# A change to a kernel

A Trainium2 kernel in Tile for eight cores. Each change is traced through the code before it is run; then its result is given, and at the end why.

## The inputs

From the reference program:

~~~python
kernel_name = 'mk_macaron_d1_jaxref_r4_f7536b'
~~~

The reference program's inputs, by name, type and shape, before any split over the cores:

~~~text
L0_attn_x: bfloat16 [4, 1024, 256]
L0_attn_in_proj_w: bfloat16 [2176, 256]
L0_attn_conv_w: bfloat16 [1024, 1, 4]
L0_attn_conv_b: bfloat16 [1024]
L0_attn_A_param: bfloat16 [16, 64, 64]
L0_attn_ln_w: bfloat16 [1024]
L0_attn_ln_b: bfloat16 [1024]
L0_attn_out_proj_w: bfloat16 [256, 1024]
L0_ffn_router_weight: bfloat16 [16, 256]
L0_ffn_e_bias: bfloat16 [16]
L0_ffn_gate_w: bfloat16 [16, 128, 256]
L0_ffn_up_w: bfloat16 [16, 128, 256]
L0_ffn_down_w: bfloat16 [16, 256, 128]
L0_ffn_sh_gate_w: bfloat16 [256, 256]
L0_ffn_sh_up_w: bfloat16 [256, 256]
L0_ffn_sh_down_w: bfloat16 [256, 256]
~~~

## The kernel

This version passes the check below. Parts that the changes do not touch are left out, as marked.

~~~python
import contextlib
from itertools import chain
import concourse.bass as bass
import concourse.tile as tile
from concourse import mybir
from concourse.masks import make_identity
from concourse.replica_groups import get_cc_xor_peer_info
BF = mybir.dt.bfloat16
F32 = mybir.dt.float32
ALU = mybir.AluOpType
ACTF = mybir.ActivationFunctionType
AX = mybir.AxisListType
E = mybir.EngineType
ALL = [list(range(8))]
NE = 16
def run(gen, n=None):
    k = 0
    while n is None or k < n:
        try:
            next(gen)
        except StopIteration:
            return
        k += 1
class Side:
    def __init__(self, *gens):
        self.q = [[0.0, g] for g in gens]
        self.pe = self.vec = 0.0
    def step(self, c):
        start = max(c[0], self.vec)
        try:
            w = next(c[1])
        except StopIteration:
            self.q.remove(c)
            return
        self.vec = start + 0.12
        c[0] = start + 0.2 * (w if isinstance(w, (int, float)) else 1)
    def go(self, pe=None, vec=0.0):
        if pe is None:
            while self.q:
                self.step(min(self.q, key=lambda c: c[0]))
            return
        self.pe += pe
        self.vec += vec
        while self.q:
            c = min(self.q, key=lambda c: c[0])
            if max(c[0], self.vec) > self.pe:
                break
            self.step(c)
        self.pe = max(self.pe, self.vec - 1.5)
        self.vec = max(self.vec, self.pe - 1.5)
    def until(self, ready):
        while not ready() and self.q:
            self.step(min(self.q, key=lambda c: c[0]))
    def add(self, gen):
        self.q.append([max(self.vec, self.pe), gen])
def input_shard_spec():
    eight = (("core_a", "core_b", "hbm"), None, None)
    return {
        "L0_attn_x": (("core_a", "core_b"), "hbm", None),
        "L0_ffn_gate_w": eight,
        "L0_ffn_up_w": eight,
        "L0_ffn_down_w": eight,
    }
class K:
    def __init__(self, tc, ins, outs):
        self.tc, self.nc, self.ins, self.out = tc, tc.nc, ins, outs[0]
    def psum(self, tag, shape, dt=F32):
        return self.pp[tag].tile(shape, dt, name=tag, tag=tag)
    def constants(self):
        nc, cp = self.nc, self.cp
        self.nhalf = cp.tile([128, 4], F32, name="nhalf")
        nc.gpsimd.memset(self.nhalf[:], -0.5)
        self.ident = cp.tile([128, 128], BF, name="ident")
        make_identity(nc, self.ident[:])
    def constants2(self):
        nc, cp = self.nc, self.cp
        self.gthr = cp.tile([128, 2, 4, 4], F32, name="gthr")
# ... lines 78 to 81 left out
        for h in range(2):
            sco = cp.tile([128, 2, 20], F32, name=f"sco{h}")
            nc.gpsimd.memset(sco[:, :, 16:20], 2.5e-21)
            mk = cp.tile([128, 2, 20], F32, name=f"mk{h}")
            nc.gpsimd.memset(mk[:, :, 16:20], -1e30)
            tv = cp.tile([128, 2, 3, 4], F32, name=f"tv{h}")
            nc.gpsimd.memset(tv[:, :, 2, :], -1e30)
            self.rt.append((sco, mk, tv))
    def constants3(self):
        nc, cp = self.nc, self.cp
        self.tri = cp.tile([128, 128], BF, name="tri")
        nc.gpsimd.memset(self.tri[:], 1.0)
        nc.gpsimd.affine_select(out=self.tri[:], in_=self.tri[:], pattern=[[1, 128]], compare_op=ALU.is_ge,
                                fill=0.0, base=0, channel_multiplier=-1)
    def ln_half(self, x, h, xnT, off, xlT=None, light=False, done=None):
        nc, wp = self.nc, self.wp
        st = wp.tile([128, 2, 6], F32, name="st")
        mv = wp.tile([128, 2, 2], F32, name="mv")
        for k in range(2):
            nc.vector.bn_stats(st[:, k, :], x[:, 2 * h + k, :])
            yield
        for k in range(2):
            nc.vector.bn_aggr(mv[:, k, :], st[:, k, :])
        rs = wp.tile([128, 2], F32, name="rs")
        self.rstd(mv[:, :, 1], rs[:], 2)
        yield 6
        xn = wp.tile([128, 2, 256], BF, name="xn")
        for k in range(2):
            nc.vector.tensor_scalar(xn[:, k, :], x[:, 2 * h + k, :], mv[:, k, 0:1], rs[:, k : k + 1],
                                    op0=ALU.subtract, op1=ALU.mult)
        if xlT is not None:
            nb = wp.tile([128, 2], F32, name="nb")
            nc.vector.scalar_tensor_tensor(nb[:], mv[:, :, 0], -1.0, rs[:], op0=ALU.mult, op1=ALU.mult)
            xl = wp.tile([128, 2, 256], BF, name="xl")
            xf = wp.tile([128, 2, 256], F32, name="xf")
            for k in range(2):
                nc.scalar.activation(xf[:, k, :], x[:, 2 * h + k, :], ACTF.Identity, scale=rs[:, k : k + 1], bias=nb[:, k : k + 1])
        yield 4
        ps = self.psum("tp", [128, 2, 256], BF)
        for k in range(2):
            for a in range(2):
                nc.tensor.transpose(ps[:, a, k * 128 : (k + 1) * 128], xn[:, k, a * 128 : (a + 1) * 128], self.ident[:])
        yield 2
        nc.scalar.copy(xnT[:, :, off + h * 256 : off + h * 256 + 256], ps[:])
        if xlT is not None:
            (nc.gpsimd if light else nc.vector).tensor_tensor(xl[:, 0, :], xf[:, 0, :], xn[:, 0, :], op=ALU.subtract)
            nc.gpsimd.tensor_tensor(xl[:, 1, :], xf[:, 1, :], xn[:, 1, :], op=ALU.subtract)
            yield 5
            ps = self.psum("tp", [128, 2, 256], BF)
            for k in range(2):
                for a in range(2):
                    nc.tensor.transpose(ps[:, a, k * 128 : (k + 1) * 128], xl[:, k, a * 128 : (a + 1) * 128], self.ident[:])
            yield 2
            (nc.scalar.copy if light else nc.vector.tensor_copy)(xlT[:], ps[:])
        if done is not None:
            done.append(True)
        yield 2
    def rstd(self, var_ap, out, n):
        nc = self.nc
        nc.vector.tensor_scalar(out, var_ap, 1e-5, None, op0=ALU.add)
        nc.gpsimd.tensor_tensor(out, out, self.nhalf[:, 0:n], op=ALU.pow)
    def route(self, h, xh, xl, res):
        nc, wp = self.nc, self.wp
        ps = self.psum("tp", [128, 2, 16], F32)
        for i in range(2):
            t = slice(i * 128, (i + 1) * 128)
            for k, (src, a) in enumerate(((xh, 0), (xh, 1), (xl, 0), (xl, 1))):
                nc.tensor.matmul(ps[:, i, :], lhsT=src[:, a, t], rhs=self.rwT[:, a, :], start=(k == 0), stop=(k == 3))
        yield 2
        th = wp.tile([128, 2, 16], F32, name="th")
        nc.scalar.activation(th[:], ps[:], ACTF.Tanh, scale=0.5)
        yield 2
        sc = wp.tile([128, 2, 16], F32, name="sc")
# ... lines 155 to 157 left out
        mx = wp.tile([128, 16], F32, name="mx")
        pr = wp.tile([128, 16], F32, name="pr")
# ... lines 160 to 165 left out
        gs = wp.tile([128, 8], F32, name="gs")
        g2 = wp.tile([128, 8], F32, name="g2")
# ... lines 168 to 177 left out
        df = wp.tile([128, 2, 4, 4], F32, name="df")
# ... lines 179 to 183 left out
        cnt = wp.tile([128, 2, 4], F32, name="cnt")
        nc.vector.tensor_reduce(cnt[:], df[:], axis=AX.X, op=ALU.add)
        yield
        mr = wp.tile([128, 2, 20], F32, name="mr")
        ws = wp.tile([128, 2, 20], F32, name="ws")
        sm = wp.tile([128, 2], F32, name="sm")
        wb = wp.tile([128, 2, 16], BF, name="wb")
# ... lines 191 to 215 left out
        wT = wp.tile([16, 256], BF, name="wT")
        nc.vector.tensor_copy(wT[:], pt[:])
        yield
        wB = wp.tile([128, 16, 256], BF, name="wB")
        wd = self.dp.tile([16, 256], BF, name="wd")
        nc.sync.dma_start(out=wd[:, :], in_=wT[:])
        for e in range(0, 16, 4):
            nc.sync.dma_start(out=wB[:, e : e + 4, :].rearrange("p e t -> p (e t)"),
                              in_=wd[e : e + 4, :].rearrange("e t -> (e t)").unsqueeze(0).to_broadcast([128, 1024]))
        res.append(wB)
        yield
    def load_weights(self, x0, xv):
        nc, ins, cp, sp = self.nc, self.ins, self.cp, self.stage
        ipw = ins["L0_attn_in_proj_w"]
        self.own = [sp.tile([128, 6, 128], BF, name=f"own{e}") for e in range(2)]
        self.sh_nat = sp.tile([128, 2, 4, 128], BF, name="sh_nat")
        self.shd = sp.tile([128, 2, 256], BF, name="shd")
        self.rw_nat = sp.tile([16, 256], BF, name="rw_nat")
        self.eb = cp.tile([128, 16], BF, name="eb")
        self.ap_nat = cp.tile([64, 1], BF, name="ap_nat")
        def own(e):
            nc.sync.dma_start(out=self.own[e][:, 0:2, :], in_=ins["L0_ffn_gate_w"][e, :, :].rearrange("i (a h) -> i a h", a=2))
            nc.sync.dma_start(out=self.own[e][:, 2:4, :], in_=ins["L0_ffn_up_w"][e, :, :].rearrange("i (a h) -> i a h", a=2))
            nc.sync.dma_start(out=self.own[e][:, 4:6, :], in_=ins["L0_ffn_down_w"][e, :, :].rearrange("(b p) i -> p b i", p=128))
# ... lines 240 to 250 left out
        self.ip_own = sp.tile([128, 2, 256], BF, name="ip_own")
        for w in range(2):
            nc.sync.dma_start(out=self.ip_own[:, w, :], in_=ipw[w * 1024 : (w + 1) * 1024, :].rearrange("(p j) h -> p j h", j=8)[:, bass.ds(pid, 1), :])
        self.ip16 = sp.tile([128, 256], BF, name="ip16")
        nc.sync.dma_start(out=self.ip16[:], in_=ipw[2048:2176, :])
        self.cw = cp.tile([128, 8, 4], BF, name="cw")
        nc.sync.dma_start(out=self.cw[:], in_=ins["L0_attn_conv_w"][:, :, :].rearrange("(p j) o k -> p j (o k)", j=8))
        self.cdiag = cp.tile([128, 8, 4, 128], BF, name="cdiag")
        self.cb = cp.tile([128, 8], BF, name="cb")
        nc.sync.dma_start(out=self.cb[:], in_=ins["L0_attn_conv_b"][:].rearrange("(p j) -> p j", j=8))
        self.lnw8 = cp.tile([128, 8], BF, name="lnw8")
        nc.sync.dma_start(out=self.lnw8[:], in_=ins["L0_attn_ln_w"][:].rearrange("(p j) -> p j", j=8))
        self.lnb8 = cp.tile([128, 8], BF, name="lnb8")
        nc.sync.dma_start(out=self.lnb8[:], in_=ins["L0_attn_ln_b"][:].rearrange("(p j) -> p j", j=8))
        self.ow_nat = cp.tile([128, 2, 1024], BF, name="ow_nat")
        nc.sync.dma_start(out=self.ow_nat[:], in_=ins["L0_attn_out_proj_w"][:, :].rearrange("(j p) c -> p j c", p=128))
        self.apw = cp.tile([128, 512], BF, name="apw")
        nc.sync.dma_start(out=self.apw[:], in_=ins["L0_attn_A_param"][:, :, :].rearrange("a b n -> (a b) n").rearrange("(p j) n -> p (j n)", j=8))
        self.ap0 = sp.tile([128, 64], BF, name="ap0")
        nc.sync.dma_start(out=self.ap0[:], in_=ins["L0_attn_A_param"][0, 0:1, :].to_broadcast([128, 64]))
        self.wall = [cp.tile([128, 8, 768], BF, name=f"wall{e}") for e in range(2)]
        self.ipT = cp.tile([128, 8, 512], BF, name="ipT")
        self.ipT16 = cp.tile([128, 2, 128], BF, name="ipT16")
        self.wsh = cp.tile([128, 2, 768], BF, name="wsh")
        self.mine = [sp.tile([128, 768], BF, name=f"mine{e}") for e in range(2)]
        self.mine_ip = sp.tile([128, 512], BF, name="mine_ip")
        self.rwT = cp.tile([128, 2, 16], BF, name="rwT")
    def expert(self, q):
        if q == 8:
            return [self.wsh[:, j, :] for j in range(2)]
        return [self.wall[q // 4][:, 2 * (q % 4) + j, :] for j in range(2)]
    def six(self, blocks):
        ps = self.psum("tp", [128, 6, 128], BF)
        for k in range(6):
            self.nc.tensor.transpose(ps[:, k, :], blocks[k], self.ident[:])
        return ps[:].rearrange("p k f -> p (k f)")
    def prep_own(self, e):
        nc = self.nc
        ps = self.six([self.own[e][:, k, :] for k in range(6)])
        nc.vector.tensor_copy(self.mine[e][:, 0:448], ps[:, 0:448])
        nc.scalar.copy(self.mine[e][:, 448:768], ps[:, 448:768])
        self.cw1.remote_dma_broadcast_einops(self.wall[e][:], self.mine[e][:], remote_sem=self.cw1.sems[e], repeat="R p f -> S p R f")
    def prep_ip(self):
        nc = self.nc
        ps = self.psum("tp", [128, 6, 128], BF)
# ... lines 296 to 300 left out
        yield
        nc.scalar.copy(self.mine_ip[:], ps[:, 0:4, :].rearrange("p k f -> p (k f)"))
        nc.vector.tensor_copy(self.ipT16[:], ps[:, 4:6, :])
        self.cw1.remote_dma_broadcast_einops(self.ipT[:], self.mine_ip[:], remote_sem=self.cw1.sems[2], repeat="R p f -> S p R f")
        yield
    def take(self, e):
        dst = self.ipT if e == 2 else self.wall[e]
        self.cw1.wait_inc(self.cw1.sems[e], 16, acquire=[dst[:]])
    def prep_router(self):
        nc = self.nc
        self.ebh = self.cp.tile([128, 2, 16], F32, name="ebh")
        nc.vector.tensor_scalar(self.ebh[:], self.eb[:].unsqueeze(1).to_broadcast([128, 2, 16]), 0.5, None, op0=ALU.add)
        ps = self.psum("tp", [128, 2, 16], BF)
        for a in range(2):
            nc.tensor.transpose(ps[:, a, :], self.rw_nat[:, a * 128 : (a + 1) * 128], self.ident[0:16, 0:16])
        nc.vector.tensor_copy(self.rwT[:], ps[:])
    def prep_shared(self):
        nc = self.nc
        yield 22
        for j in range(2):
            ps = self.six([self.sh_nat[:, j, k, :] for k in range(4)] + [self.shd[:, b, j * 128 : (j + 1) * 128] for b in range(2)])
            yield
            nc.vector.tensor_copy(self.wsh[:, j, 0:512], ps[:, 0:512])
            nc.scalar.mul(self.wsh[:, j, 512:768], ps[:, 512:768], 0.5)
            yield 2
        self.shared_ready = True
    def prep_pool(self):
        nc, cp, sp = self.nc, self.cp, self.stage
        self.cbf = cp.tile([128, 8], F32, name="cbf")
        self.owT = cp.tile([128, 8, 258], BF, name="owT")
        self.lnwf = cp.tile([128, 8], F32, name="lnwf")
        nc.gpsimd.memset(self.owT[:, :, 256:258], 1.0)
        nc.gpsimd.tensor_copy(self.cbf[:], self.cb[:])
        nc.gpsimd.tensor_copy(self.lnwf[:], self.lnw8[:])
    def prep_taps(self, js):
        nc = self.nc
        for j in js:
            nc.gpsimd.tensor_tensor(self.cdiag[:, j, :, :], self.ident[:].unsqueeze(1).to_broadcast([128, 4, 128]),
                                    self.cw[:, j, :].unsqueeze(2).to_broadcast([128, 4, 128]), op=ALU.mult)
    def prep_ssm(self):
        nc, cp, sp = self.nc, self.cp, self.stage
        self.bterm = cp.tile([128, 256], F32, name="bterm")
        owr = cp.tile([128, 8, 256], BF, name="owr")
        Sb = cp.tile([128, 256], F32, name="Sb")
        for q in range(4):
            ps = self.psum("tp", [128, 2, 256], BF)
            for jj in range(2):
                j = q * 2 + jj
                for o in range(2):
                    nc.tensor.transpose(ps[:, jj, o * 128 : (o + 1) * 128],
                                        self.ow_nat[:, o, :].rearrange("p (c j) -> p j c", j=8)[:, j, :], self.ident[:])
            yield 2
            nc.scalar.copy(owr[:, q * 2 : q * 2 + 2, :], ps[:])
            yield 3
        ps = self.psum("tp", [128, 2, 256], F32)
        for w, src in ((0, self.lnw8), (1, self.lnb8)):
            for j in range(8):
                nc.tensor.matmul(ps[:, w, :], lhsT=src[:, j : j + 1].to_broadcast([128, 128]), rhs=owr[:, j, :],
                                 start=(j == 0), stop=(j == 7))
            yield 4
        nc.scalar.activation(Sb[:], ps[:, 0, :], ACTF.Copy, scale=1.0 / 1024)
        nc.scalar.copy(self.bterm[:], ps[:, 1, :])
        yield
        for j in range(8):
            nc.vector.scalar_tensor_tensor(self.owT[:, j, 0:256], owr[:, j, :], self.lnwf[:, j : j + 1], Sb[:], op0=ALU.mult, op1=ALU.subtract)
            yield 2
    def power_exponents(self):
        nc, sp = self.nc, self.stage
        self.io = sp.tile([64, 1024], F32, name="io")
        nc.gpsimd.iota(self.io[:, 0:512], pattern=[[1, 512]], base=1, channel_multiplier=0, allow_small_or_imprecise_dtypes=True)
        nc.gpsimd.iota(self.io[:, 512:1024], pattern=[[-1, 512]], base=511, channel_multiplier=0, allow_small_or_imprecise_dtypes=True)
        self.iom = sp.tile([64, 256], F32, name="iom")
        nc.gpsimd.iota(self.iom[:, 0:128], pattern=[[-1, 128]], base=64, channel_multiplier=0, allow_small_or_imprecise_dtypes=True)
        nc.gpsimd.iota(self.iom[:, 128:256], pattern=[[1, 128]], base=-64, channel_multiplier=0, allow_small_or_imprecise_dtypes=True)
    def prep_powers(self):
        nc, cp = self.nc, self.cp
        a = cp.tile([64, 1], F32, name="a_dec")
        na = cp.tile([64, 1], F32, name="na_dec")
        ac = cp.tile([64, 1], F32, name="ac")
        nc.vector.tensor_scalar(ac[:], self.ap_nat[:], 0.225, None, op0=ALU.min)
        nc.scalar.activation(a[:], ac[:], ACTF.Exp)
        nc.scalar.mul(na[:], a[:], -1.0)
        self.pw = cp.tile([64, 1024], F32, name="pw")
        self.pm = cp.tile([64, 256], F32, name="pm")
        nc.scalar.activation(self.pm[:], self.iom[:], ACTF.Exp, scale=na[:])
        yield
        nc.scalar.activation(self.pw[:], self.io[:], ACTF.Exp, scale=na[:])
    def ffn(self, xh, ready, wres, res, lag, share=False, last=False, order=None):
        nc, hp = self.nc, self.hp
        if not ready:
            self.side.until(lambda: ready)
        acc = None if last else self.psum("acc", [128, 2, 256])
        res.append(acc)
        gate, val, hs = {}, {}, {}
        def up(q):
            if q == 8 and not self.shared_ready:
                self.side.until(lambda: self.shared_ready)
            g = self.psum("gu", [128, 2, 256])
            u = self.psum("gu", [128, 2, 256])
            wt = self.expert(q)
            for o, dst in ((0, g), (256, u)):
                for j in range(2):
                    for a in range(2):
                        nc.tensor.matmul(dst[:, j, :], lhsT=wt[j][:, o + a * 128 : o + a * 128 + 128], rhs=xh[:, a, :], start=(a == 0), stop=(a == 1))
            sg = hp.tile([128, 2, 256], BF, name="sg")
            nc.scalar.activation(sg[:], g[:], ACTF.Silu)
            gate[q], val[q] = sg, u
        def mult(q):
            h = hp.tile([128, 2, 256], BF, name="h", tag="h", bufs=18)
            nc.vector.tensor_tensor(h[:], gate.pop(q)[:], val.pop(q)[:], op=ALU.mult)
            hs[q] = h
        def weigh(q):
            if q < 8:
                self.side.until(lambda: wres)
                (nc.gpsimd if share and q % 2 else nc.vector).tensor_tensor(hs[q][:], hs[q][:], wres[0][:, 2 * q : 2 * q + 2, :], op=ALU.mult)
        def down(q, n, tiles=(0, 1)):
            h = hs[q]
            wt = self.expert(q)
            for j in range(2):
                for i in tiles:
                    nc.tensor.matmul(acc[:, i, :], lhsT=h[:, j, i * 128 : (i + 1) * 128], rhs=wt[j][:, 512:768],
                                     start=(n == 0 and i == 0 and j == 0), stop=(n == 8 and j == 1), skip_group_check=True)
        order = order or [8] + list(range(8))
        for n in range(9 + lag):
            if n < 9:
                up(order[n])
                yield n, 1.05, 0.0
            if 1 <= n <= 9:
                mult(order[n - 1])
                yield n, 0.0, 0.6
            if n >= lag and not last:
                down(order[n - lag], n - lag)
            if lag - 1 <= n < 8 + lag:
                weigh(order[n - lag + 1])
            yield n, 0.53 if n >= lag else 0.0, 0.33 if n >= lag - 1 else 0.0
        if last:
            acc = [self.psum("acc", [128, 256]) for _ in range(2)]
            res[0] = acc
            for i in range(2):
                for n in range(9):
                    for j in range(2):
                        nc.tensor.matmul(acc[i][:], lhsT=hs[order[n]][:, j, i * 128 : (i + 1) * 128], rhs=self.expert(order[n])[j][:, 512:768],
                                         start=(n == 0 and j == 0), stop=(n == 8 and j == 1))
                yield 100 + i, 1.0, 0.0
    def decay_flag(self):
        nc, cp, sp = self.nc, self.cp, self.stage
        E = mybir.EngineType
        ne = sp.tile([128, 8, 64], F32, name="ne")
        big = sp.tile([128, 65], BF, name="big")
        fl = sp.tile([128, 1], BF, name="fl")
        one = sp.tile([128, 1], BF, name="one")
        fi = cp.tile([1, 1], mybir.dt.int32, name="fi")
        apv = self.apw[:].rearrange("p (j n) -> p j n", j=8)
        nc.gpsimd.memset(one[:], 1.0)
        nc.gpsimd.tensor_tensor(ne[:], apv, self.ap0[:].unsqueeze(1).to_broadcast([128, 8, 64]), op=ALU.subtract)
        nc.gpsimd.tensor_tensor(ne[:], ne[:], ne[:], op=ALU.mult)
        nv = ne[:].rearrange("p j n -> p (j n)")
        for w in (256, 128, 64, 32, 16, 8, 4, 2, 1):
            nc.gpsimd.tensor_tensor(nv[:, 0:w], nv[:, 0:w], nv[:, w : 2 * w], op=ALU.add)
        yield
        nc.vector.tensor_scalar(big[:, 0:64], self.ap0[:], 0.22, None, op0=ALU.is_gt)
        nc.vector.tensor_scalar(big[:, 64:65], nv[:, 0:1], 0.0, None, op0=ALU.not_equal)
        yield
        nc.vector.tensor_reduce(fl[:], big[:], axis=AX.X, op=ALU.max)
        yield 6
        ps = self.psum("tp", [1, 1], F32)
        nc.tensor.matmul(ps[:], lhsT=fl[:], rhs=one[:], start=True, stop=True)
        yield 2
        nc.vector.tensor_copy(fi[:], ps[:])
        yield 4
        self.flag = nc.values_load(fi[0:1, 0:1], engines=[E.Pool, E.SP], min_val=0, max_val=128)
        yield
    def scan_setup(self):
        flat = lambda t: t[:].rearrange("p a b -> p (a b)")
        jn = lambda ap: ap.rearrange("p (j n) -> p j n", j=8)
        nt = lambda ap: ap.rearrange("p (n t) -> p n t", n=64)
        f = flat(self.ow_nat).bitcast(F32)
        self.sA, self.sS = jn(f[:, 0:512]), jn(f[:, 512:1024])
        self.sM = self.yg[:, :, 256:384].bitcast(F32)
        self.sE = jn(flat(self.x0).bitcast(F32)[:, 0:512])
        self.sF = jn(flat(self.lo0))
        self.sB, self.sC = nt(flat(self.xc)[:, 0:4096]), nt(self.cdiag[:].rearrange("p j k c -> p (j k c)"))
        self.bcd = self.dp.tile([64, 1024], BF, name="bcd", tag="bcd", bufs=1)
        self.std = self.dp.tile([64, 1024], BF, name="std", tag="std", bufs=1)
    def scan_step(self, t):
        nc = self.nc
        nc.gpsimd.tensor_tensor(self.sM, self.sx[:, :, t : t + 1].to_broadcast([128, 8, 64]),
                                self.sB[:, :, t % 64].unsqueeze(1).to_broadcast([128, 8, 64]), op=ALU.mult)
        nc.gpsimd.tensor_tensor(self.sS, self.sS, self.sA, op=ALU.mult)
        nc.gpsimd.tensor_tensor(self.sS, self.sS, self.sM, op=ALU.add)
    def scan_load(self, dst, w, t):
        self.nc.sync.dma_start(out=dst, in_=self.bcd[:, 512 * w + t : 512 * w + t + 64].unsqueeze(0).to_broadcast([128, 64, 64]))
    def scan_state(self):
        nc = self.nc
        nc.sync.dma_start(out=self.bcd[:, :], in_=self.bcr[0:64, :, :].rearrange("n w t -> n (w t)"))
        nc.gpsimd.memset(self.sM, 2.718281828459045)
        nc.gpsimd.tensor_scalar(self.sE, self.apw[:].rearrange("p (j n) -> p j n", j=8), 5.0, None, op0=ALU.min)
        nc.gpsimd.tensor_tensor(self.sA, self.sM, self.sE, op=ALU.pow)
        nc.gpsimd.tensor_scalar(self.sE, self.sA, -1.0, None, op0=ALU.mult)
        nc.gpsimd.tensor_tensor(self.sA, self.sM, self.sE, op=ALU.pow)
        nc.gpsimd.memset(self.sS, 0.0)
        for t in range(512):
            if t % 64 == 0:
                self.scan_load(self.sB, 0, t)
            self.scan_step(t)
        nc.gpsimd.tensor_copy(self.sF, self.sS)
        nc.sync.dma_start(out=self.std[:, :].rearrange("n (a f) -> (n a) f", a=2), in_=self.sF.rearrange("p j n -> p (j n)"))
        nc.sync.dma_start(out=self.st_out[:], in_=self.std[:, :])
    def scan_outputs(self):
        nc = self.nc
        nc.sync.dma_start(out=self.std[:, :], in_=self.st_in[:])
        nc.sync.dma_start(out=self.sF.rearrange("p j n -> p (j n)"), in_=self.std[:, :].rearrange("n (a f) -> (n a) f", a=2))
        nc.gpsimd.tensor_copy(self.sS, self.sF)
        for t in range(512):
            if t % 64 == 0:
                self.scan_load(self.sB, 0, t)
                self.scan_load(self.sC, 1, t)
            self.scan_step(t)
            nc.gpsimd.tensor_tensor(self.sM, self.sS, self.sC[:, :, t % 64].unsqueeze(1).to_broadcast([128, 8, 64]), op=ALU.mult)
            for w in (32, 16, 8, 4, 2, 1):
                nc.gpsimd.tensor_tensor(self.sM[:, :, 0:w], self.sM[:, :, 0:w], self.sM[:, :, w : 2 * w], op=ALU.add)
            dst = self.yg if t < 256 else self.sz
            nc.gpsimd.tensor_tensor(dst[:, :, t : t + 1], self.sz[:, :, t : t + 1], self.sM[:, :, 0:1], op=ALU.mult)
        nc.gpsimd.tensor_tensor(self.y2[:, :, 0:256], self.yg[:, :, 0:256], self.yg[:, :, 0:256], op=ALU.mult)
        nc.gpsimd.memset(self.Cx[:], 0.0)
        nc.gpsimd.memset(self.sxT[:], 1.0)
        nc.gpsimd.memset(self.G[:], 0.0)
        nc.gpsimd.memset(self.G[0:1, 0, :], 1.0)
    def ssm_tiles(self):
        lt = self.late
        self.xc = lt.tile([128, 8, 516], BF, name="xc")
        self.sx = lt.tile([128, 8, 512], BF, name="sx")
        self.sxT = lt.tile([128, 4, 8, 128], BF, name="sxT")
        self.sz = lt.tile([128, 8, 512], BF, name="sz")
        self.bcr = self.xnT
        self.Bmid = lt.tile([64, 4, 128], BF, name="Bmid")
        self.Bend = lt.tile([64, 4, 128], BF, name="Bend")
        self.Bw = lt.tile([64, 512], BF, name="Bw")
        self.Cmid = lt.tile([64, 4, 128], BF, name="Cmid")
        self.Cx = lt.tile([64, 4, 4, 128], BF, name="Cx")
        self.BwT = lt.tile([128, 4, 64], BF, name="BwT")
        self.st_out = lt.tile([64, 1024], BF, name="st_out")
        self.G = lt.tile([128, 4, 512], BF, name="G")
        self.yg = lt.tile([128, 8, 512], BF, name="yg")
        self.y2 = self.xc
    def proj_x(self, xnT, h):
        nc = self.nc
        t = slice(4 + 256 * h, 260 + 256 * h)
        for q in range(4):
            p = self.psum("gu", [128, 2, 256])
            for j in range(2):
                for a in range(2):
                    nc.tensor.matmul(p[:, j, :], lhsT=self.ipT[:, 2 * q + j, a * 128 : a * 128 + 128], rhs=xnT[:, a, t], start=(a == 0), stop=(a == 1))
            if h == 0 and q % 2:
                nc.vector.tensor_copy(self.xc[:, 2 * q : 2 * q + 2, t], p[:])
            else:
                nc.scalar.copy(self.xc[:, 2 * q : 2 * q + 2, t], p[:])
            yield
    def proj_z(self, xnT, h):
        nc = self.nc
        t = slice(4 + 256 * h, 260 + 256 * h)
        for q in range(4):
            p = self.psum("gu", [128, 2, 256])
            for j in range(2):
                for a in range(2):
                    nc.tensor.matmul(p[:, j, :], lhsT=self.ipT[:, 2 * q + j, 256 + a * 128 : 384 + a * 128], rhs=xnT[:, a, t], start=(a == 0), stop=(a == 1))
            nc.scalar.activation(self.sz[:, 2 * q : 2 * q + 2, 256 * h : 256 * h + 256], p[:], ACTF.Silu)
            yield
    def proj_bc(self, xnT, h):
        nc = self.nc
        t = slice(4 + 256 * h, 260 + 256 * h)
        p = self.psum("gu", [64, 2, 256])
        for w in range(2):
            for a in range(2):
                nc.tensor.matmul(p[:, w, :], lhsT=self.ipT16[:, a, 64 * w : 64 * w + 64], rhs=xnT[:, a, t], start=(a == 0), stop=(a == 1))
        yield
        nc.scalar.copy(self.bcr[0:64, :, 256 * h : 256 * h + 256], p[:])
        bv = p[:, 0, :].rearrange("n (i t) -> n i t", i=2)
        cv = p[:, 1, :].rearrange("n (i t) -> n i t", i=2)
        i2 = slice(2 * h, 2 * h + 2)
        bc = lambda ap: ap.unsqueeze(1).to_broadcast([64, 2, 128])
        nc.vector.tensor_tensor(self.Bw[:, 256 * h : 256 * h + 256], p[:, 0, :], self.pw[:, 512 + 256 * h : 768 + 256 * h], op=ALU.mult)
        yield
        nc.vector.tensor_tensor(self.Bmid[:, i2, :], bv, bc(self.pm[:, 0:128]), op=ALU.mult)
        yield
        nc.vector.tensor_tensor(self.Bend[:, i2, :], bv, bc(self.pw[:, 896:1024]), op=ALU.mult)
        yield
        nc.vector.tensor_tensor(self.Cmid[:, i2, :], cv, bc(self.pm[:, 128:256]), op=ALU.mult)
        yield
        for d in range(2 * h + 2):
            lo = max(d, 2 * h)
            n = 2 * h + 2 - lo
            nc.vector.tensor_tensor(self.Cx[:, d, lo : lo + n, :], cv[:, lo - 2 * h : 2, :],
                                    self.pw[:, d * 128 : (d + 1) * 128].unsqueeze(1).to_broadcast([64, n, 128]), op=ALU.mult)
            yield
    def conv(self, xnT):
        nc = self.nc
        ph = self.psum("tp", [128, 8, 4], F32)
        for j in range(8):
            for a in range(2):
                nc.tensor.matmul(ph[:, j, :], lhsT=self.ipT[:, j, a * 128 : a * 128 + 128], rhs=xnT[:, a, 0:4], start=(a == 0), stop=(a == 1))
        nc.vector.tensor_copy(self.xc[:, :, 0:4], ph[:])
        def back(q):
            pt = self.psum("tp", [128, 4, 2, 128], BF)
            for i in range(4):
                for j in range(2):
                    nc.tensor.transpose(pt[:, i, j, :], self.sx[:, 2 * q + j, i * 128 : (i + 1) * 128], self.ident[:])
            nc.vector.tensor_copy(self.sxT[:, :, 2 * q : 2 * q + 2, :], pt[:])
        for j in range(8):
            p = self.psum("gu", [128, 512])
            for k in range(4):
                nc.tensor.matmul(p[:], lhsT=self.cdiag[:, j, k, :], rhs=self.xc[:, j, 1 + k : 513 + k], start=(k == 0), stop=(k == 3))
            nc.scalar.activation(self.sx[:, j, :], p[:], ACTF.Silu, bias=self.cbf[:, j : j + 1])
            if j >= 3 and j % 2:
                back((j - 3) // 2)
            yield
        pt = self.psum("tp", [128, 4, 64], BF)
        for i in range(4):
            nc.tensor.transpose(pt[:, i, :], self.Bw[:, i * 128 : (i + 1) * 128], self.ident[0:64, 0:64])
        nc.vector.tensor_copy(self.BwT[:], pt[:])
        back(3)
    def state(self):
        nc = self.nc
        for q in range(2):
            ps = self.psum("acc", [64, 512])
            for i in range(4):
                nc.tensor.matmul(ps[:], lhsT=self.BwT[:, i, :], rhs=self.sxT[:, i, q * 4 : q * 4 + 4, :].rearrange("p j c -> p (j c)"),
                                 start=(i == 0), stop=(i == 3))
            nc.vector.tensor_copy(self.st_out[:, q * 512 : (q + 1) * 512], ps[:])
    def gmat(self):
        nc, G = self.nc, self.G
        for j in range(4):
            pg = self.psum("gu", [128, 512])
            o = j * 128
            nc.tensor.matmul(pg[0:64, o : o + 64], lhsT=self.Bmid[:, j, 0:64], rhs=self.Cmid[:, j, 0:64], start=True, stop=True, skip_group_check=True)
            nc.tensor.matmul(pg[:, o + 64 : o + 128], lhsT=self.Bmid[:, j, :], rhs=self.Cmid[:, j, 64:128], start=True, stop=True, skip_group_check=True)
            for i in range(j + 1, 4):
                nc.tensor.matmul(pg[:, i * 128 : (i + 1) * 128], lhsT=self.Bend[:, j, :], rhs=self.Cx[:, i - j - 1, i, :], start=True, stop=True, skip_group_check=True)
            nc.vector.tensor_tensor(G[0:64, j, o : o + 64], pg[0:64, o : o + 64], self.tri[0:64, 0:64], op=ALU.mult)
            nc.vector.tensor_tensor(G[:, j, o + 64 : o + 128], pg[:, o + 64 : o + 128], self.tri[:, 64:128], op=ALU.mult)
            if j < 3:
                nc.scalar.copy(G[:, j, o + 128 : 512], pg[:, o + 128 : 512])
    def y_part(self, h, qs):
        nc = self.nc
        t0 = 256 * h
        for q in qs:
            p = self.psum("gu", [128, 2, 256])
            for jj in range(2):
                j = 2 * q + jj
                for s in range(2 * h + 2):
                    lo = max(s * 128, t0)
                    nc.tensor.matmul(p[:, jj, lo - t0 : 256], lhsT=self.sxT[:, s, j, :], rhs=self.G[:, s, lo : t0 + 256],
                                     start=(s == 0), stop=False, skip_group_check=True)
                for k in range(2):
                    i = 2 * h + k
                    nc.tensor.matmul(p[:, jj, k * 128 : (k + 1) * 128], lhsT=self.st_in[:, j * 128 : (j + 1) * 128], rhs=self.Cx[:, i, i, :],
                                     start=False, stop=(k == 1), skip_group_check=True)
            yield 1.6, 0.0
            j2 = slice(2 * q, 2 * q + 2)
            nc.vector.tensor_tensor(self.yg[:, j2, t0 : t0 + 256], self.sz[:, j2, t0 : t0 + 256], p[:], op=ALU.mult)
            nc.scalar.activation(self.y2[:, j2, t0 : t0 + 256], self.yg[:, j2, t0 : t0 + 256], ACTF.Square)
            yield 0.0, 0.6
    def y_out(self, h, po, q):
        nc = self.nc
        t0 = 256 * h
        for k in range(2):
            t = slice(t0 + k * 128, t0 + (k + 1) * 128)
            for j in (2 * q, 2 * q + 1):
                nc.tensor.matmul(po[k][:, 0:257], lhsT=self.yg[:, j, t], rhs=self.owT[:, j, 0:257],
                                 start=(j == 0), stop=False, skip_group_check=True)
    def y_squares(self, h, po):
        nc = self.nc
        t0 = 256 * h
        for k in range(2):
            t = slice(t0 + k * 128, t0 + (k + 1) * 128)
            for j in range(8):
                nc.tensor.matmul(po[k][:, 257:258], lhsT=self.y2[:, j, t], rhs=self.owT[:, j, 256:257],
                                 start=False, stop=(j == 7), skip_group_check=True)
    def y_norm(self, h, po, x1b, x2):
        nc, wp = self.nc, self.wp
        ss = wp.tile([128, 2, 2], F32, name="ss")
        for k in range(2):
            nc.vector.tensor_scalar(ss[:, k, :], po[k][:, 256:258], 1.0 / 1024, None, op0=ALU.mult)
        yield
        v = wp.tile([128, 2], F32, name="v_ssm")
        nc.vector.tensor_tensor(v[:], ss[:, :, 0], ss[:, :, 0], op=ALU.mult)
        yield
        nc.vector.tensor_tensor(v[:], ss[:, :, 1], v[:], op=ALU.subtract)
        rs = wp.tile([128, 2], F32, name="rs_ssm")
        self.rstd(v[:], rs[:], 2)
        yield 6
        for k in range(2):
            i = 2 * h + k
            nc.vector.scalar_tensor_tensor(x2[:, i, :], po[k][:, 0:256], rs[:, k : k + 1], x1b[:, i, :], op0=ALU.mult, op1=ALU.add)
            yield
    def exchange(self, k, dst, src):
        tc, cc = self.tc, self.cc
        recv = cc.sems[k]
        for arm in tc.SwitchCoreId([mybir.EngineType.Pool], n=128):
            peer = get_cc_xor_peer_info(arm.logical, 1)
            n = bin(peer.peer_dma_mask).count("1")
            if arm.logical % 2 == 0:
                cc.remote_dma(dst[:], src[:], remote_sem=recv, pid=peer.peer_pid, routing_id=peer.peer_routing_id,
                              dma_engine_mask=peer.peer_dma_mask)
            else:
                cc.wait_entry_barrier(synchronizes=[dst[:]])
                cc.wait_inc(recv, n, acquire=[dst[:]])
    def gather(self, k, i, xo):
# ... lines 709 to 717 left out
        for arm in tc.SwitchCoreId([mybir.EngineType.Pool], n=128):
            r = arm.logical % 8
            if r == 0:
                cc.wait_entry_barrier(synchronizes=[dst[:]])
                cc.wait_inc(recv, total, acquire=[dst[:]])
            else:
                peer = get_cc_xor_peer_info(arm.logical, r)
                cc.remote_dma(dst[:, r, :, :], xo[:], remote_sem=recv, pid=peer.peer_pid,
# ... lines 726 to 730 left out
    def run(self):
        tc, nc, ins = self.tc, self.nc, self.ins
        with contextlib.ExitStack() as es:
            self.cp = es.enter_context(tc.sbuf_pool(name="cp", bufs=1))
            self.wp = es.enter_context(tc.sbuf_pool(name="wp", bufs=2))
            self.hp = es.enter_context(tc.sbuf_pool(name="hp", bufs=3))
            self.dp = es.enter_context(tc.tile_pool(name="dp", bufs=2, space=bass.MemoryType.DRAM))
            ses = contextlib.ExitStack()
            self.stage = ses.enter_context(tc.sbuf_pool(name="stage", bufs=1))
            self.pp = {
                "gu": es.enter_context(tc.psum_pool(name="gu", bufs=4)),
                "acc": es.enter_context(tc.psum_pool(name="acc", bufs=2)),
                "tp": es.enter_context(tc.psum_pool(name="tp", bufs=2)),
            }
            cp = self.cp
            x0 = cp.tile([128, 4, 256], BF, name="x0")
            self.st_in = cp.tile([64, 1024], BF, name="st_in")
            self.halo = cp.tile([128, 2, 4], BF, name="halo")
            self.every = {i: cp.tile([128, 8, n, 256], BF, name=f"every{i}") for i, n in ((0, 2), (2, 1), (3, 1))}
            xv = ins["L0_attn_x"][0, :, :].rearrange("(i p) h -> p i h", p=128)
            ces = contextlib.ExitStack()
            with tc.manual_schedule(engines={E.PE, E.DVE, E.Activation, E.Pool, E.SP}):
                self.load_weights(x0, xv)
                self.constants()
                self.body(es, ses, ces, x0)
                ces.close()
    def body(self, es, ses, ces, x0):
        tc, nc, cp = self.tc, self.nc, self.cp
        xnT = cp.tile([128, 2, 512], BF, name="xnT")
        self.xnT, self.x0 = xnT, x0
        xnT2 = cp.tile([128, 2, 516], BF, name="xnT2")
        xnT3 = cp.tile([128, 2, 512], BF, name="xnT3")
        self.xnT3 = xnT3
        x1 = cp.tile([128, 4, 256], F32, name="x1")
        x1b = x1
        x2 = cp.tile([128, 4, 256], F32, name="x2")
        hsend = cp.tile([128, 2, 4], BF, name="hsend")
        hv = lambda t, h: t[:, :, 256 * h : 256 * h + 256]
        i2 = lambda h: slice(2 * h, 2 * h + 2)
        lo = {h: cp.tile([128, 2, 256], BF, name=f"xlT{h}") for h in (1, 0)}
        self.lo0 = lo[0]
        wB = {h: [] for h in range(4)}
        acc = {h: [] for h in range(4)}
        c1 = contextlib.ExitStack()
        self.cw1 = c1.enter_context(tc.collective(replica_groups=ALL, sems=3, shared_outs=[self.wall[0][:], self.wall[1][:], self.ipT[:]]))
        self.shared_ready = False
        rdA, rd3 = [], []
        self.power_exponents()
        self.prep_own(0)
        lnB = self.ln_half(x0, 1, xnT, 0, lo[1])
        run(lnB, 3)
        powers = self.prep_powers()
        run(powers, 1)
        run(lnB, 1)
        self.prep_own(1)
        run(lnB, 2)
        run(powers)
        self.constants2()
        self.prep_router()
        run(lnB)
        ffnB = self.ffn(hv(xnT, 1), [True], wB[0], acc[0], 9, order=[0, 1, 2, 3, 8, 4, 5, 6, 7])
        ffnA = self.ffn(hv(xnT, 0), rdA, wB[1], acc[1], 9)
        def half_a():
            yield 8
            yield from self.ln_half(x0, 0, xnT, 0, lo[0], done=rdA)
            yield from self.route(0, hv(xnT, 0), lo[0], wB[1])
        self.side = side = Side(self.route(1, hv(xnT, 1), lo[1], wB[0]), self.prep_shared(), half_a())
        side.go(1.5)
        self.take(0)
        flag = self.decay_flag()
        def pool_work():
            yield 20
            self.take(1)
            yield 4
            self.prep_taps(range(0, 2))
            yield 4
            yield from self.prep_ip()
            run(flag, 1)
            self.prep_taps(range(2, 5))
            self.prep_pool()
            nc.gpsimd.memset(self.st_in[:].bitcast(F32), 0.0)
            nc.gpsimd.memset(self.halo[:], 0.0)
            for t in self.every.values():
                nc.gpsimd.memset(t[:].bitcast(F32), 0.0)
            self.constants3()
            self.prep_taps(range(5, 8))
            self.take(2)
            c1.close()
            self.cc = ces.enter_context(tc.collective(replica_groups=ALL, sems=5,
                                        shared_outs=[self.halo[:], self.st_in[:]] + [t[:] for t in self.every.values()]))
            yield
        side.add(pool_work())
        for n, pe, vec in ffnB:
            side.go(pe, vec)
            if n >= 9:
                for _ in range(3):
                    n, pe, vec = next(ffnA)
                    side.go(pe, vec)
        side.go()
        def after_b():
            nc.vector.tensor_tensor(x1[:, 2:4, :], x0[:, 2:4, :], acc[0][0][:], op=ALU.add)
            yield 4
            yield from self.ln_half(x1, 1, xnT2, 4)
            nc.vector.tensor_copy(hsend[:], xnT2[:, :, 512:516])
            yield
            self.exchange(0, self.halo, hsend)
            yield
        after = after_b()
        run(after, 4)
        self.side = side = Side(chain(after, flag))
        for n, pe, vec in ffnA:
            side.go(pe, vec)
        side.go()
        ses.close()
        self.late = es.enter_context(tc.sbuf_pool(name="late", bufs=1, reuse_waits="tile"))
        self.ssm_tiles()
        def after_a():
            nc.vector.tensor_tensor(x1[:, 0:2, :], x0[:, 0:2, :], acc[1][0][:], op=ALU.add)
            yield
            yield from self.ln_half(x1, 0, xnT2, 4)
            nc.vector.tensor_copy(xnT2[:, :, 0:4], self.halo[:])
            nc.gpsimd.memset(self.G[64:128, :, :].bitcast(F32), 0.0)
            yield
        def residual():
            for h in (1, 0):
                nc.gpsimd.tensor_tensor(x1b[:, i2(h), :], x1[:, i2(h), :], self.bterm[:].unsqueeze(1).to_broadcast([128, 2, 256]), op=ALU.add)
            yield
        side = Side(after_a())
        bc1 = self.proj_bc(xnT2, 1)
        run(bc1, 1)
        pz = self.proj_z(xnT2, 1)
        for _ in chain(self.proj_x(xnT2, 1), (next(pz) for _ in range(3))):
            side.go(0.55)
        side.go()
        run(self.proj_x(xnT2, 0))
        run(pz)
        late = Side(chain(bc1, self.proj_bc(xnT2, 0)), chain(self.prep_ssm(), residual()))
        for _ in self.conv(xnT2):
            late.go(1.1)
        late.go()
        self.state()
        self.scan_setup()
        with tc.If(self.flag > 0):
            self.scan_state()
        self.exchange(1, self.st_in, self.st_out)
        self.gmat()
        run(self.proj_z(xnT2, 0))
        po = [self.psum("acc", [128, 258]) for _ in range(2)]
        run(self.y_part(0, range(4)))
        with tc.If(self.flag > 0):
            self.scan_outputs()
        for q in range(4):
            self.y_out(0, po, q)
        self.y_squares(0, po)
        self.side = side = Side(chain(self.y_norm(0, po, x1b, x2), self.ln_half(x2, 0, xnT3, 0, lo[0]),
                                      self.route(0, hv(xnT3, 0), lo[0], wB[2])))
        for pe, vec in self.y_part(1, range(4)):
            side.go(pe, vec)
        po = [self.psum("acc", [128, 258]) for _ in range(2)]
        for q in range(4):
            self.y_out(1, po, q)
            side.go(1.05, 0.0)
        self.y_squares(1, po)
        side.add(chain(self.y_norm(1, po, x1b, x2), self.ln_half(x2, 1, xnT3, 0, lo[1], light=True, done=rd3),
                       self.route(1, hv(xnT3, 1), lo[1], wB[3])))
        f2a = self.ffn(hv(xnT3, 0), [True], wB[2], acc[2], 9, share=True)
        ffnB = self.ffn(hv(xnT3, 1), rd3, wB[3], acc[3], 9, last=True)
        for n, pe, vec in f2a:
            side.go(pe, vec)
            if n >= 9:
                for _ in range(3):
                    n, pe, vec = next(ffnB)
                    side.go(pe, vec)
        side.go()
        xo = {i: cp.tile([128, n, 256], BF, name=f"xo{i}") for i, n in ((0, 2), (2, 1), (3, 1))}
        nc.vector.tensor_tensor(xo[0][:], x2[:, 0:2, :], acc[2][0][:], op=ALU.add)
        self.gather(2, 0, xo[0])
        for n, pe, vec in ffnB:
            if n >= 100:
                i = n - 100
                nc.vector.tensor_tensor(xo[2 + i][:, 0, :], x2[:, 2 + i, :], acc[3][0][i][:], op=ALU.add)
                self.gather(3 + i, 2 + i, xo[2 + i])
def kernel(tc: tile.TileContext, ins: dict, outs: list) -> None:
    K(tc, ins, outs).run()
~~~

## The check

Each version is built for the chip and then run in the instruction-level simulator with its race detector on. The run must end, and the outputs must be finite and agree with the reference within bounds. A version can fail by a data race, a semaphore race, a deadlock, NaN or inf, wrong values, a read of memory that it has not written, or a refusal by the build. The simulator fills memory that was never written with NaN and refuses most reads of bytes that still belong to an earlier tile. Tile gives a tile its slot at its first write; tiles of one tag take their slots in the order in which the code first writes them, while other ready work may be reordered; a deadlock over slots is found when the kernel is built.

## Change 1, to the kernel above

~~~diff
--- before.py
+++ after.py
@@ -93,7 +93,7 @@
         nc.gpsimd.memset(self.tri[:], 1.0)
         nc.gpsimd.affine_select(out=self.tri[:], in_=self.tri[:], pattern=[[1, 128]], compare_op=ALU.is_ge,
                                 fill=0.0, base=0, channel_multiplier=-1)
-    def ln_half(self, x, h, xnT, off, xlT=None, light=False, done=None):
+    def ln_half(self, x, h, xnT, off, xlT=None, light=False, done=None, copy=None):
         nc, wp = self.nc, self.wp
         st = wp.tile([128, 2, 6], F32, name="st")
         mv = wp.tile([128, 2, 2], F32, name="mv")
@@ -122,7 +122,7 @@
             for a in range(2):
                 nc.tensor.transpose(ps[:, a, k * 128 : (k + 1) * 128], xn[:, k, a * 128 : (a + 1) * 128], self.ident[:])
         yield 2
-        nc.scalar.copy(xnT[:, :, off + h * 256 : off + h * 256 + 256], ps[:])
+        (copy or nc.scalar.copy)(xnT[:, :, off + h * 256 : off + h * 256 + 256], ps[:])
         if xlT is not None:
             (nc.gpsimd if light else nc.vector).tensor_tensor(xl[:, 0, :], xf[:, 0, :], xn[:, 0, :], op=ALU.subtract)
             nc.gpsimd.tensor_tensor(xl[:, 1, :], xf[:, 1, :], xn[:, 1, :], op=ALU.subtract)
@@ -351,7 +351,8 @@
                                         self.ow_nat[:, o, :].rearrange("p (c j) -> p j c", j=8)[:, j, :], self.ident[:])
             yield 2
             nc.scalar.copy(owr[:, q * 2 : q * 2 + 2, :], ps[:])
-            yield 3
+            yield 4
+        yield 3
         ps = self.psum("tp", [128, 2, 256], F32)
         for w, src in ((0, self.lnw8), (1, self.lnb8)):
             for j in range(8):
@@ -361,9 +362,12 @@
         nc.scalar.activation(Sb[:], ps[:, 0, :], ACTF.Copy, scale=1.0 / 1024)
         nc.scalar.copy(self.bterm[:], ps[:, 1, :])
         yield
+        self.owr, self.Sb = owr, Sb
+    def fold(self):
+        nc, owr, Sb = self.nc, self.owr, self.Sb
         for j in range(8):
             nc.vector.scalar_tensor_tensor(self.owT[:, j, 0:256], owr[:, j, :], self.lnwf[:, j : j + 1], Sb[:], op0=ALU.mult, op1=ALU.subtract)
-            yield 2
+            yield
     def power_exponents(self):
         nc, sp = self.nc, self.stage
         self.io = sp.tile([64, 1024], F32, name="io")
@@ -385,7 +389,7 @@
         nc.scalar.activation(self.pm[:], self.iom[:], ACTF.Exp, scale=na[:])
         yield
         nc.scalar.activation(self.pw[:], self.io[:], ACTF.Exp, scale=na[:])
-    def ffn(self, xh, ready, wres, res, lag, share=False, last=False, order=None):
+    def ffn(self, xh, ready, wres, res, lag, share=(), last=False, order=None):
         nc, hp = self.nc, self.hp
         if not ready:
             self.side.until(lambda: ready)
@@ -412,7 +416,7 @@
         def weigh(q):
             if q < 8:
                 self.side.until(lambda: wres)
-                (nc.gpsimd if share and q % 2 else nc.vector).tensor_tensor(hs[q][:], hs[q][:], wres[0][:, 2 * q : 2 * q + 2, :], op=ALU.mult)
+                (nc.gpsimd if q in share else nc.vector).tensor_tensor(hs[q][:], hs[q][:], wres[0][:, 2 * q : 2 * q + 2, :], op=ALU.mult)
         def down(q, n, tiles=(0, 1)):
             h = hs[q]
             wt = self.expert(q)
@@ -447,8 +451,8 @@
         E = mybir.EngineType
         ne = sp.tile([128, 8, 64], F32, name="ne")
         big = sp.tile([128, 65], BF, name="big")
-        fl = sp.tile([128, 1], BF, name="fl")
-        one = sp.tile([128, 1], BF, name="one")
+        fl = cp.tile([128, 1], BF, name="fl")
+        one = cp.tile([128, 1], BF, name="one")
         fi = cp.tile([1, 1], mybir.dt.int32, name="fi")
         apv = self.apw[:].rearrange("p (j n) -> p j n", j=8)
         nc.gpsimd.memset(one[:], 1.0)
@@ -551,7 +555,7 @@
             for j in range(2):
                 for a in range(2):
                     nc.tensor.matmul(p[:, j, :], lhsT=self.ipT[:, 2 * q + j, a * 128 : a * 128 + 128], rhs=xnT[:, a, t], start=(a == 0), stop=(a == 1))
-            if h == 0 and q % 2:
+            if h == 0 and q != 2:
                 nc.vector.tensor_copy(self.xc[:, 2 * q : 2 * q + 2, t], p[:])
             else:
                 nc.scalar.copy(self.xc[:, 2 * q : 2 * q + 2, t], p[:])
@@ -789,7 +793,7 @@
         self.prep_router()
         run(lnB)
         ffnB = self.ffn(hv(xnT, 1), [True], wB[0], acc[0], 9, order=[0, 1, 2, 3, 8, 4, 5, 6, 7])
-        ffnA = self.ffn(hv(xnT, 0), rdA, wB[1], acc[1], 9)
+        ffnA = self.ffn(hv(xnT, 0), rdA, wB[1], acc[1], 9, share=(5, 7))
         def half_a():
             yield 8
             yield from self.ln_half(x0, 0, xnT, 0, lo[0], done=rdA)
@@ -820,24 +824,26 @@
                                         shared_outs=[self.halo[:], self.st_in[:]] + [t[:] for t in self.every.values()]))
             yield
         side.add(pool_work())
+        def after_b():
+            nc.vector.tensor_tensor(x1[:, 2:4, :], x0[:, 2:4, :], acc[0][0][:], op=ALU.add)
+            yield 4
+            yield from self.ln_half(x1, 1, xnT2, 4)
+            nc.vector.tensor_copy(hsend[:], xnT2[:, :, 512:516])
+            yield
+            self.exchange(0, self.halo, hsend)
+            yield
+        after = after_b()
         for n, pe, vec in ffnB:
             side.go(pe, vec)
+            if n == 17:
+                run(after, 2)
             if n >= 9:
                 for _ in range(3):
                     n, pe, vec = next(ffnA)
                     side.go(pe, vec)
         side.go()
-        def after_b():
-            nc.vector.tensor_tensor(x1[:, 2:4, :], x0[:, 2:4, :], acc[0][0][:], op=ALU.add)
-            yield 4
-            yield from self.ln_half(x1, 1, xnT2, 4)
-            nc.vector.tensor_copy(hsend[:], xnT2[:, :, 512:516])
-            yield
-            self.exchange(0, self.halo, hsend)
-            yield
-        after = after_b()
-        run(after, 4)
-        self.side = side = Side(chain(after, flag))
+        run(after, 2)
+        self.side = side = Side(chain(after, (next(flag) for _ in range(2))))
         for n, pe, vec in ffnA:
             side.go(pe, vec)
         side.go()
@@ -847,7 +853,7 @@
         def after_a():
             nc.vector.tensor_tensor(x1[:, 0:2, :], x0[:, 0:2, :], acc[1][0][:], op=ALU.add)
             yield
-            yield from self.ln_half(x1, 0, xnT2, 4)
+            yield from self.ln_half(x1, 0, xnT2, 4, copy=nc.vector.tensor_copy)
             nc.vector.tensor_copy(xnT2[:, :, 0:4], self.halo[:])
             nc.gpsimd.memset(self.G[64:128, :, :].bitcast(F32), 0.0)
             yield
@@ -864,7 +870,7 @@
         side.go()
         run(self.proj_x(xnT2, 0))
         run(pz)
-        late = Side(chain(bc1, self.proj_bc(xnT2, 0)), chain(self.prep_ssm(), residual()))
+        late = Side(chain(bc1, self.proj_bc(xnT2, 0)), chain(flag, self.prep_ssm(), residual()))
         for _ in self.conv(xnT2):
             late.go(1.1)
         late.go()
@@ -874,9 +880,12 @@
             self.scan_state()
         self.exchange(1, self.st_in, self.st_out)
         self.gmat()
-        run(self.proj_z(xnT2, 0))
+        fold = self.fold()
+        for _ in self.proj_z(xnT2, 0):
+            run(fold, 1)
         po = [self.psum("acc", [128, 258]) for _ in range(2)]
-        run(self.y_part(0, range(4)))
+        for _ in self.y_part(0, range(4)):
+            run(fold, 1)
         with tc.If(self.flag > 0):
             self.scan_outputs()
         for q in range(4):
@@ -893,7 +902,7 @@
         self.y_squares(1, po)
         side.add(chain(self.y_norm(1, po, x1b, x2), self.ln_half(x2, 1, xnT3, 0, lo[1], light=True, done=rd3),
                        self.route(1, hv(xnT3, 1), lo[1], wB[3])))
-        f2a = self.ffn(hv(xnT3, 0), [True], wB[2], acc[2], 9, share=True)
+        f2a = self.ffn(hv(xnT3, 0), [True], wB[2], acc[2], 9, share=(1, 3, 5, 7))
         ffnB = self.ffn(hv(xnT3, 1), rd3, wB[3], acc[3], 9, last=True)
         for n, pe, vec in f2a:
             side.go(pe, vec)
~~~

### Trace

1. Hunks in order.
   - `ln_half`: a `copy` argument picks the engine that evacuates the first `tp` tile into `xnT`.
   - `prep_ssm`: pacing yields change, `owr` and `Sb` become attributes, and the eight `owT` writes move to `fold`.
   - `ffn`: `share` becomes a collection of q values.
   - `decay_flag`: `fl` and `one` move from `stage` to `cp`.
   - `proj_x`: for h=0, q 0, 1 and 3 go to `nc.vector`.
   - `ffnA` gets `share=(5, 7)`.
   - `after_b` is defined earlier, and two of its steps run at n == 17.
   - `flag` is split: two steps beside `after`, the rest in `late`.
   - `after_a` evacuates on `nc.vector`.
   - `fold` is stepped in `proj_z` and `y_part`.
   - `f2a` gets `share=(1, 3, 5, 7)`.

2. `copy=nc.vector.tensor_copy` receives `(xnT[...], ps[:])`, destination first, as the scalar call does. VectorE reads bf16 PSUM and writes SBUF, both legal. In `after_a` the halo copy to `xnT2[:, :, 0:4]` follows on the same engine over other columns. Other callers leave `copy` None and get `nc.scalar.copy`. Closed.

3. Is all of `owT[:, 0:8, 0:256]` written before `y_out(0)`? Each resume of `fold` performs one j. `proj_z` yields 4 times, giving j=0..3; `y_part(0, range(4))` yields 2×4=8 times, giving j=4..7 on its first four. The remaining resumes meet the end, and `run` returns on StopIteration. `y_out` stands after that loop, so eight of eight precede it. Columns 256:258 still come from the memset in `prep_pool`.

4. Are the sources of `fold` intact that late? `owr`, `Sb` and `lnwf` are `cp` tiles with their own names. `late.go()` drains `prep_ssm`, so `self.owr` and `self.Sb` are set before `self.fold()` is first resumed. `scan_setup` overlays `ow_nat`, `yg`, `x0`, `lo0`, `xc` and `cdiag`; none is `owr`, `Sb`, `lnwf` or `owT`. The last `ow_nat` reader, the q=3 transposes, also comes before `scan_setup`. The overlays do not reach `fold`.

5. `flag` resumes. `run(flag, 1)` in `pool_work` does the Pool sums. The two `next(flag)` calls perform `big` (yield) and `tensor_reduce(fl)` (yield 6). `late` then does the matmul, the `fi` copy and `values_load`. The generator expression makes exactly two calls and the generator has yields left, so no StopIteration escapes inside it.

6. Which bytes does the late part read after `ses.close()`? In SBUF only `fl`, `one` and `fi`, all now in `cp`. `ne`, `big` and `ap0` remain in `stage`, but their last reader is the reduce, emitted before `ses.close()`. `one` is written by the gpsimd memset in the first part. The added `cp` bytes are two [128,1] bf16 tiles. `self.flag` is assigned during `late`, which drains before the first `tc.If(self.flag > 0)`.

7. Can the flag's `tp` tile or `prep_ssm`'s deadlock against `conv`, since `tp` has two slots? `Side` times, roughly: flag matmul 0 to 0.4, `fi` copy to 1.2, `values_load` to 1.4. Then the q tiles are written at 1.4, 2.6, 3.8, 5.0 and copied at 1.8, 3.0, 4.2, 5.4. The `go` limits are 1.1, 2.2, 3.3, 4.4, 5.5. Each tile is therefore written and copied within one `go`, with no `conv` allocation between.

8. The two-row `ps` follows: w=0 at 6.8 and w=1 at 7.6, both in the seventh `go` (limit 7.7); Sb and `bterm` at 8.4, in the eighth (8.8). Between them `conv` emits only one `tp` tile, that of `back(2)`, taking the other slot and copied on DVE at once. Small shifts from the 0.12 vector pacing could move the evacuation past `pt` and `back(3)`. Even then each of those tiles is freed by its own adjacent DVE copy, and the evacuation sits on ACT, whose earlier Silu work needs only work already emitted. Two groups in one bank are sequential: w=0 finishes before the `start` of w=1, which clears bits and not data. No cycle appears.

9. `after` at n == 17. The test runs on the value from `ffnB`, before the inner loop rebinds n. With lag 9, n=17 yields once, after `down(order[8], 8)` with stop set, so `acc[0]` is complete in program order before `x1[:, 2:4]` reads it. `run(after, 2)` does x1 and the first `bn_stats`; the later `run(after, 2)` does the second `bn_stats` and aggr/rstd. That is the old four steps. `acc[0]` and `acc[1]` occupy the two `acc` slots, so early A downs (30 A steps reach n=11) do not contend.

10. Does `after` reach `exchange` before `self.cc` exists? The first two steps stop inside `ln_half`; the exchange comes after `side.go()` has drained `pool_work`, which sets `self.cc`. `st` and `mv` have two buffers, and the earlier `half_a` normalization had ended when `rdA` let `ffnA` start. Settled.

11. Weighing 5 and 7 on Pool: `hs[q]` and `wres[0]` are SBUF tiles, so the Trainium skill's ban on GPSIMD access to PSUM is not touched. Order `[8,0..7]` puts weigh(5) at n=14 and weigh(7) at n=16, beside the exchange. On an odd core, Pool may wait for the halo before the weigh, and PE `down` then waits too. The even peer's send needs its own B half: DVE `hsend`, Pool `pow`, PE transposes and the `nc.scalar.copy` into `xnT2`. None needs a message from the odd core's A half. Program order on each core is a valid order, so no cycle closes. Tile orders the in-place multiply against `mult` and `down`.

12. `proj_x`: three DVE evacuations of `gu` go to distinct `xc` slices; bank accesses are ordered by Tile. `f2a` with (1,3,5,7) equals the old odd test for q<8. `values_load` on Pool and SP waits on `fi`, which needs PE and DVE work emitted before it; that work does not wait on later Pool instructions.

13. The left-out lines of `constants2`, `route`, `prep_ip`, `load_weights` and `gather` are not altered, so they decide nothing visible. The riskiest new access is the late matmul on `fl` and `one` after `stage` is released, closed by `fl = cp.tile(...)` and `one = cp.tile(...)`. Next is the `owT` read, closed by 12 resumes against 8 writes. The forecast is a pass.

Verdict before the run: it passes the check (chance of passing: 90 in 100).

### Result

The version passed the check.

## Why change 1 passed

A near version deadlocked:

~~~text
concourse.bass_interp.DeadlockException: Deadlock detected!
Tile gu_1103 (needed by I-1104, InstMatmult from kernel.py::557) is waiting for a slot of tag 'gu' (without tag= or offset=, a tile's tag is its name) of pool 'gu' (bufs=4); all of that tag's slots are held by gu_1070, gu_1075, gu_1086, gu_1097.
If the tiles on a line above must be live at the same time, raise bufs= for their tag or give some of them another tag.
Core 0, ins I-1053, BassTilePoolBoundary (release boundary of pool stage) from kernel.py::850 deadlocked waiting for instruction I-1194, InstTensorScalarPtr from kernel.py::465 to complete in instruction I-1053
[cut]
~~~

From that version to this one:

~~~diff
--- before.py
+++ after.py
@@ -452,6 +452,6 @@
         ne = sp.tile([128, 8, 64], F32, name="ne")
         big = sp.tile([128, 65], BF, name="big")
-        fl = sp.tile([128, 1], BF, name="fl")
-        one = sp.tile([128, 1], BF, name="one")
+        fl = cp.tile([128, 1], BF, name="fl")
+        one = cp.tile([128, 1], BF, name="one")
         fi = cp.tile([1, 1], mybir.dt.int32, name="fi")
         apv = self.apw[:].rearrange("p (j n) -> p j n", j=8)
@@ -844,5 +844,5 @@
         side.go()
         run(after, 2)
-        self.side = side = Side(after)
+        self.side = side = Side(chain(after, (next(flag) for _ in range(2))))
         for n, pe, vec in ffnA:
             side.go(pe, vec)
~~~

The weakest place is `ses.close()`: any `stage` access emitted after it must finish before the release, yet stands behind work that needs the released space. This version emits the flag's part that touches `big`, `ne` and `ap0` earlier, through `chain(after, (next(flag) for _ in range(2)))`, drained by `side.go()` before `ses.close()`. What remains (matmul, `fi` copy, `values_load`) uses `fl`, `one` and `fi`, all now `cp` tiles.

The near version had `Side(after)`, so `big` was written inside `late`, after the close. The message says the `stage` release boundary I-1053 waits for I-1194, the InstTensorScalarPtr that is the `big` comparison with 0.22. I-1053 precedes it. The message also shows I-1104, a `proj_x` matmul, short of a `gu` slot. Likely the missing `proj_x` evacuations write `self.xc`, a `late` tile on `stage` bytes that I-1194 still uses, and I-1194 stands behind the h=0 ones on DVE in the manual order; the four holders are likely one `proj_bc` tile and three `proj_x` tiles.

The rule, from the message: a pool's release waits for every instruction on its tiles, so in a fixed engine order none may stand behind work that waits for that release. Moving the two steps while `fl` and `one` stayed in `stage` was not run.

On a chip. No chip run of this version is shown, and a pass in the simulator leaves that open.

The trace in hindsight. The forecast was right. Steps 5 and 6 decided it: two resumes before the close, and in SBUF only `cp` tiles read after it.

Step 7 is false: "written and copied within one `go`, with no `conv` allocation between". With both chains sharing `vec`, the q=1 tile is written near 2.92 and copied at 3.32, past 3.3, and `back(0)` falls between; the q=3 tile is written near 5.32 and copied at 5.72, past 5.5, with `back(1)` between. The second slot and the DVE copy of each `back` cover both.

Step 8: "both in the seventh" is false: w=1 starts near 7.92, in the eighth.

Step 11: "Pool may wait for the halo before the weigh" is false: `wait_inc` only announces a count to come and by default holds no engine. That core's later accesses to `self.halo` wait for it; the weigh and `down` touch other tiles, so it puts no wait in front of them.

The pass settles the slot and exchange doubts.

To carry over. When a generator is split across a pool's close, list every tile of that pool its later steps touch, writes included, and check that each such step is emitted before the close or uses a pool that stays open.
